# A change to a kernel

A Trainium2 kernel in raw Bass. Each change is traced through the code before it is run; then its result is given, and at the end why.

## The inputs

From the reference program:

~~~python
kernel_name = 'mk_dlrm_tower_d1_rec_r8_0ac960'
~~~

The reference program's inputs, by name, type and shape:

~~~text
dense_ctx: float32 [512, 16]
ids: int32 [512, 39]
tbl_0: float32 [125000, 16]
tbl_1: float32 [1250, 16]
tbl_2: float32 [12500, 16]
tbl_3: float32 [1000, 16]
tbl_4: float32 [1250, 16]
tbl_5: float32 [1250, 16]
tbl_6: float32 [1000, 16]
tbl_7: float32 [1000, 16]
tbl_8: float32 [12500, 16]
tbl_9: float32 [1000, 16]
tbl_10: float32 [12500, 16]
tbl_11: float32 [12500, 16]
tbl_12: float32 [125000, 16]
tbl_13: float32 [12500, 16]
tbl_14: float32 [1250, 16]
tbl_15: float32 [125000, 16]
tbl_16: float32 [12500, 16]
tbl_17: float32 [1000, 16]
tbl_18: float32 [12500, 16]
tbl_19: float32 [125000, 16]
tbl_20: float32 [1000, 16]
tbl_21: float32 [12500, 16]
tbl_22: float32 [12500, 16]
tbl_23: float32 [1250, 16]
tbl_24: float32 [125000, 16]
tbl_25: float32 [12500, 16]
tbl_26: float32 [1000, 16]
tbl_27: float32 [1000, 16]
tbl_28: float32 [12500, 16]
tbl_29: float32 [1250, 16]
tbl_30: float32 [1250, 16]
tbl_31: float32 [125000, 16]
tbl_32: float32 [1000, 16]
tbl_33: float32 [125000, 16]
tbl_34: float32 [12500, 16]
tbl_35: float32 [125000, 16]
tbl_36: float32 [1250, 16]
tbl_37: float32 [1000, 16]
tbl_38: float32 [125000, 16]
W_top1: float32 [272, 512]
b_top1: float32 [512]
W_top2: float32 [512, 256]
b_top2: float32 [256]
W_top3: float32 [256, 1]
L0_rec_w0: float32 [39, 39, 128]
L0_rec_w1: float32 [39, 64, 128]
L0_rec_w2: float32 [39, 64, 128]
L0_rec_b0: float32 [128]
L0_rec_b1: float32 [128]
L0_rec_b2: float32 [128]
~~~

## The kernel

This version passes the check below. Parts that the changes do not touch are left out, as marked.

~~~python
import concourse.bass as bass
from concourse import mybir
from contextlib import ExitStack
BATCH, FIELDS, DIM = 512, 39, 16
PART = 128
OUT = 128
KEEP = OUT // 2
SUB = 32
N = DIM * SUB
CHUNKS = BATCH // SUB
BY = PART // SUB
GATHERS = -(-FIELDS // BY)
ROT = FIELDS // 2 + 1
ROT_PER_TILE = PART // FIELDS
T0 = -(-ROT // ROT_PER_TILE)
TURN = FIELDS + 1
ROWS0 = ROT_PER_TILE * TURN
LAST0 = (ROT - (T0 - 1) * ROT_PER_TILE) * TURN
T1 = -(-FIELDS // 2)
SKEW = 11
LAST = T1 - 1
TIMES = 5
LINES = TIMES * FIELDS
GT = 2
G0 = -(-T0 // GT)
G1 = T1 // GT
SPLIT = {0: (1,), 1: (2, 4, 6, 8), 2: (2, 5, 8)}
GROUPS = {0: G0, 1: G1, 2: G1}
WHOLE_SLOTS = 4
RAW_SLOTS = 2
PART_SLOTS = 4
LAG = 2
SECTION = 4
SECTIONS = T1 // SECTION
STORES = 2 * BY
FOLDS = 3
FIRST_ROWS, FIRST_KEPT = 11, 2
H1, H2, DENSE = 512, 256, 16
DENSE_AT = (0, 32, 64)
DENSE_ROWS = DENSE_AT[-1] + DENSE
def tiles_of(layer, g):
    return range(GT * g, min(T0 if layer == 0 else T1 - 1, GT * g + GT))
def whole_tiles(layer):
    return [t for g in range(GROUPS[layer]) if g not in SPLIT[layer] for t in tiles_of(layer, g)]
def split_tiles(layer):
    return [t for g in SPLIT[layer] for t in tiles_of(layer, g)]
def tower(nc, A, fields, out):
    fp32, fp32r, i32 = mybir.dt.float32, mybir.dt.float32r, mybir.dt.int32
    ALU, ACT = mybir.AluOpType, mybir.ActivationFunctionType
    RELU = ACT.Relu
    with ExitStack() as ctx:
        def sb(name, shape, dt=fp32):
            return ctx.enter_context(nc.sbuf_tensor(name, shape, dt))
        def bank(name):
            return ctx.enter_context(nc.psum_tensor(name, [PART, N], fp32))
        def sem(name):
            return ctx.enter_context(nc.semaphore(name))
        W = {n: len(whole_tiles(n)) for n in range(3)}
        P0, P1, P2 = (len(split_tiles(n)) for n in range(3))
        PARTS = P0 + P1 + P2 + 2
        w = [sb(f"w{n}", [PART, W[n], OUT]) for n in range(3)]
        w_high = sb("w_high", [PART, PARTS, OUT], fp32r)
        w_low = sb("w_low", [PART, PARTS, OUT], fp32r)
        wt3 = sb("wt3", [PART, H2 // PART])
        bias = sb("bias", [PART, 3])
        bt1 = sb("bt1", [PART, H1 // PART])
        bt2 = sb("bt2", [PART, H2 // PART])
        ident = sb("ident", [PART, PART])
        ids_all = sb("ids_all", [PART, CHUNKS, GATHERS], i32)
        base = sb("base", [PART, GATHERS], i32)
        rows_all = sb("rows_all", [PART, CHUNKS, GATHERS], i32)
        emb = [sb(f"emb{n}", [PART, GATHERS * DIM]) for n in range(2)]
        xt = sb("xt", [PART, 2, PART])
        rot = sb("rot", [PART, T0, N])
        rep = sb("rep", [ROWS0, N])
        bc = [sb(f"bc{n}", [PART, T1, N]) for n in range(2)]
        whole = sb("whole", [PART, WHOLE_SLOTS, GT, N])
        raw = sb("raw", [PART, RAW_SLOTS, GT, N])
        high = sb("high", [PART, PART_SLOTS, GT, N], fp32r)
        low = sb("low", [PART, PART_SLOTS, GT, N], fp32r)
        stack_raw = sb("stack_raw", [PART, N])
        stack = sb("stack", [PART, N], fp32r)
        direct = [sb("direct01", [PART, N]), sb("direct2", [PART, N])]
        halves = [sb(f"sum{n}", [PART, n * SUB]) for n in (8, 4, 2)]
        logits = sb("logits", [PART, 2, BATCH])
        dense = sb("dense", [PART, BATCH // PART, DENSE_ROWS])
        dense_parts = sb("dense_parts", [DENSE_ROWS, BATCH], fp32r)
        rows = bc[1][:, :, :].rearrange("p a n -> p (a n)").rearrange("p (t s) -> p t s", s=OUT)
        to_split = rows[:, 0:PARTS, :]
# ... lines 90 to 92 left out
        wt1_parts = w_high[0:DENSE_ROWS, 0:H1 // OUT, :]
        wt2 = bc[0][:, 3:5, :].rearrange("p a (b n) -> p (a b) n", n=H2)
        h1 = whole[:, 0:2].rearrange("p a b n -> p (a b) n")
        h2 = whole[:, 2]
        y = whole[0:1, 3, 0]
        z = [bank(f"z{n}") for n in range(3)]
        xk = [bank(f"xk{n}") for n in range(2)]
        tp = bank("tp")
        top = [bank(f"top{n}") for n in range(2)]
        left0 = top[1][0:ROWS0, :]
        h1_banks = (top[0], top[1], tp, z[0])
        ids_in = sem("ids_in")
        w0_in = sem("w0_in")
        split_in = sem("split_in")
# ... lines 107 to 116 left out
        gathered = [sem(f"gathered{n}") for n in range(2)]
        transposed = sem("transposed")
        xt_ready = sem("xt_ready")
# ... lines 120 to 122 left out
        rot_first = sem("rot_first")
        rot_rest = sem("rot_rest")
        bc_in = [[sem(f"bc_in{b}_{n}") for n in range(SECTIONS)] for b in range(2)]
        whole_ready = sem("whole_ready")
        whole_free = sem("whole_free")
        raw_ready = sem("raw_ready")
        high_ready = sem("high_ready")
        low_ready = sem("low_ready")
        parts_free = sem("parts_free")
        stack_ready = sem("stack_ready")
        stack_high = sem("stack_high")
        stack_low = sem("stack_low")
        stack_free = sem("stack_free")
        x_ready = [sem(f"x_ready{n}") for n in range(2)]
        d_ready = [sem(f"d_ready{n}") for n in range(3)]
# ... lines 138 to 142 left out
        dense_high = sem("dense_high")
        top_high = sem("top_high")
        top_parts = sem("top_parts")
        dense_ready = sem("dense_ready")
        h1_done = sem("h1_done")
        h1_ready = sem("h1_ready")
# ... lines 149 to 154 left out
        CHUNK_ROWS = LINES * N
        ROWS = (ROWS0, PART, PART)
        PHASES = range(1, CHUNKS)
        IN = range(CHUNKS)
        STEPS = [(0, 0), (1, 0), (0, 1), (2, 0), (0, 2), (1, 1)]
        STEPS += [(layer, p + 2 - layer) for p in PHASES for layer in range(3) if p + 2 - layer in IN]
        EACH = [(layer, c, g) for layer, c in STEPS for g in range(GROUPS[layer])]
        WHOLE_NO = {x: n for n, x in enumerate(x for x in EACH if x[2] not in SPLIT[x[0]])}
        SPLIT_NO = {x: n for n, x in enumerate(x for x in EACH if x[2] in SPLIT[x[0]])}
        STACK_NO = {x: n for n, x in enumerate(x for x in STEPS if x[0])}
        FOLDED = [(0, 0), (1, 0), (0, 1), (0, 2), (1, 1)]
        FOLDED += [x for p in range(1, CHUNKS + 1) for x in ((2, p - 1), (0, p + 2), (1, p + 1)) if x[1] in IN]
        FOLD_NO = {x: n for n, x in enumerate(FOLDED)}
        PART_AT = {(layer, t): n for n, (layer, t) in enumerate((m, t) for m in range(3) for t in split_tiles(m))}
        WHOLE_AT = {(m, t): n for m in range(3) for n, t in enumerate(whole_tiles(m))}
        def wholes_to(layer, c, g):
            return max(WHOLE_NO[layer, c, h] for h in range(g + 1) if h not in SPLIT[layer]) + 1
        def splits_to(layer, c, g):
            return max(SPLIT_NO[layer, c, h] for h in range(g + 1) if h in SPLIT[layer]) + 1
        def layer0_read(engine, c):
            engine.wait_ge(whole_ready, wholes_to(0, c, G0 - 1))
            engine.wait_ge(raw_ready, splits_to(0, c, G0 - 1))
        def store_rows(queue, c, part):
            at, turns, again = c * CHUNK_ROWS, GATHERS * N, FIELDS * N
            first, width = (0, PART) if part == 0 else (PART // DIM, (GATHERS - PART // DIM) * DIM)
            for f in range(BY):
                if part and f == BY - 1:
                    width = (FIELDS - f * GATHERS - first) * DIM
                queue.dma_start(bass.AP(fields.tensor, at + f * turns + first * N, [[SUB, width], [again, TIMES], [1, SUB]]),
                                xt[0:width, part, None, f * SUB:(f + 1) * SUB].to_broadcast([width, TIMES, SUB])).then_inc(stored, 16)
        @block.sync
        def _(sp):
# ... lines 187 to 193 left out
            def store(c):
                sp.wait_ge(xt_ready, 2 * (c + 1))
                store_rows(sp, c, 0)
                if c:
                    store_rows(sp, c, 1)
                sp.wait_ge(stored, (c + 1) * 16 * STORES)
            def load_rotations(c):
                at = c * CHUNK_ROWS
                if c > 1:
                    sp.wait_ge(left_ready, c - 1)
                elif c:
                    layer0_read(sp, 0)
                for r in range(ROT_PER_TILE):
                    src = bass.AP(fields.tensor, at, [[N, TURN], [1, N]])
                    sp.dma_start(rep[r * TURN:(r + 1) * TURN, :], src).then_inc(rep_in, 16)
                if c > 1:
                    layer0_read(sp, c - 1)
                for first, last, arrived in ((0, GT, rot_first), (GT, T0, rot_rest)):
                    src = bass.AP(fields.tensor, at + first * ROT_PER_TILE * N, [[N, PART], [ROT_PER_TILE * N, last - first], [1, N]])
                    sp.dma_start(rot[:, first:last, :], src).then_inc(arrived, 16)
            def load_broadcasts(c, sections=range(SECTIONS)):
                at, b = c * CHUNK_ROWS, c % 2
                if c == 1:
                    sp.wait_ge(w0_ready, 2)
                    sp.wait_ge(w_high_ready, 2)
                    sp.wait_ge(w_low_ready, 2)
                for n in sections:
                    first, end = SECTION * n, min(LAST, SECTION * (n + 1))
                    if c >= 2:
                        g = (end - 1) // GT
                        sp.wait_ge(whole_ready, wholes_to(2, c - 2, g))
                        if g >= SPLIT[2][0]:
                            sp.wait_ge(raw_ready, splits_to(2, c - 2, g))
                    src = bass.AP(fields.tensor, at + (SKEW * first % FIELDS) * N, [[N, PART], [SKEW * N, end - first], [1, N]])
                    sp.dma_start(bc[b][:, first:end, :], src).then_inc(bc_in[b][n], 16)
                if SECTIONS - 1 not in sections:
                    return
                if c >= 2:
                    sp.wait_ge(stack_ready, STACK_NO[2, c - 2] + 1)
                for half in range(2):
                    src = bass.AP(fields.tensor, at + (SKEW * LAST % FIELDS) * N, [[N, KEEP], [1, N]])
                    sp.dma_start(bc[b][half * KEEP:(half + 1) * KEEP, LAST, :], src).then_inc(bc_in[b][SECTIONS - 1], 16)
# ... lines 236 to 246 left out
                    store(c)
                    load_rotations(c)
                load_broadcasts(c - 1)
            sp.wait_ge(whole_ready, wholes_to(2, CHUNKS - 2, G1 - 1))
            sp.wait_ge(raw_ready, splits_to(2, CHUNKS - 2, G1 - 1))
            sp.wait_ge(stack_ready, STACK_NO[2, CHUNKS - 2] + 1)
            sp.dma_start(wt1[:, :, :], A["W_top1"][0:2 * OUT, :].rearrange("(t p) n -> p t n", p=PART)).then_inc(top_in, 16)
            for row in DENSE_AT:
# ... lines 255 to 260 left out
        def _(pool):
# ... lines 262 to 266 left out
            pool.wait_ge(ids_in, 32)
            pool.tensor_tensor(rows_all[:, :, :], ids_all[:, :, :], base[:, None, :].to_broadcast([PART, CHUNKS, GATHERS]), ALU.add).then_inc(rows_ready, 1)
            pool.wait_ge(rows_ready, 1)
            def gather(c):
                if c >= 2:
                    pool.wait_ge(transposed, c - 1)
                for j in range(GATHERS):
                    pool.indirect_dma_start(emb[c % 2][:, j * DIM:(j + 1) * DIM], None, A["tables"],
                                            bass.IndirectOffsetOnAxis(rows_all[:, c, j:j + 1], 0)).then_inc(gathered[c % 2], 16)
            def landed(c):
                pool.wait_ge(gathered[c % 2], (c // 2 + 1) * 16 * GATHERS)
            issued = {"folds": 0, "stacks": 0}
            def own_done():
                if issued["folds"]:
                    pool.wait_ge(folded, FOLDS * issued["folds"])
                if issued["stacks"]:
                    pool.wait_ge(stack_low, issued["stacks"])
            def stack_part(layer, c):
                own_done()
                pool.wait_ge(stack_high, STACK_NO[layer, c] + 1)
                pool.tensor_tensor(stack[KEEP:PART, :], stack_raw[KEEP:PART, :], stack[KEEP:PART, :], ALU.subtract).then_inc(stack_low, 1)
                issued["stacks"] += 1
            def fold(layer, c):
                n = FOLDS * FOLD_NO[layer, c]
                part = (slice(0, KEEP), slice(KEEP, PART), slice(0, PART))[layer]
                column = layer // 2
                src, width = direct[column], N // 2
                own_done()
                pool.wait_ge(d_ready[layer], c + 1)
                pool.tensor_tensor(halves[0][part, :], src[part, 0:width], src[part, width:2 * width], ALU.add).then_inc(d_free[layer], 1)
                pool.wait_ge(d_free[layer], c + 1)
                pool.tensor_tensor(halves[1][part, :], halves[0][part, 0:width // 2], halves[0][part, width // 2:width], ALU.add).then_inc(folded, 1)
                pool.wait_ge(folded, n + 1)
                pool.tensor_tensor(halves[2][part, :], halves[1][part, 0:width // 4], halves[1][part, width // 4:width // 2], ALU.add).then_inc(folded, 1)
                pool.wait_ge(folded, n + 2)
                pool.tensor_tensor(logits[part, column, c * SUB:(c + 1) * SUB], halves[2][part, 0:SUB], halves[2][part, SUB:2 * SUB], ALU.add).then_inc(folded, 1)
                issued["folds"] += 1
            for c in range(3):
                gather(c)
            landed(1)
            landed(2)
            fold(0, 0)
            stack_part(1, 0)
            own_done()
            gather(3)
            landed(3)
            fold(1, 0)
            fold(0, 1)
            stack_part(2, 0)
            own_done()
            gather(4)
            landed(4)
            stack_part(1, 1)
            fold(0, 2)
            fold(1, 1)
            for p in range(1, CHUNKS + 1):
                if p + 4 in IN:
                    own_done()
                    gather(p + 4)
                    landed(p + 4)
                fold(2, p - 1)
                if p + 1 in IN:
                    stack_part(1, p + 1)
                if p + 2 in IN:
                    fold(0, p + 2)
                if p + 1 in IN:
                    fold(1, p + 1)
# ... lines 334 to 336 left out
        def _(act):
# ... lines 338 to 347 left out
            def turned(c):
                act.wait_ge(transposed, c + 1)
                if c:
                    act.wait_ge(stored, c * 16 * STORES)
                rest = GATHERS * DIM - PART
                act.activation(xt[:, 0, :], tp[:, 0:PART], ACT.Copy).then_inc(xt_ready, 1)
                act.activation(xt[0:rest, 1, :], tp[0:rest, PART:2 * PART], ACT.Copy).then_inc(xt_ready, 1)
            def left_factor(c):
                act.wait_ge(rep_in, (c + 1) * 16 * ROT_PER_TILE)
                layer0_read(act, c - 1)
                act.activation(left0, rep[:, :], ACT.Copy).then_inc(left_ready, 1)
            def high_part(layer, c, g):
                k, m = SPLIT_NO[layer, c, g], ROWS[layer]
                act.wait_ge(raw_ready, k + 1)
                if k >= PART_SLOTS:
                    act.wait_ge(parts_free, k + 1 - PART_SLOTS)
                act.activation(high[0:m, k % PART_SLOTS], raw[0:m, k % RAW_SLOTS], ACT.Copy).then_inc(high_ready, 1)
            def stack_part(layer, c):
                n = STACK_NO[layer, c]
                act.wait_ge(stack_ready, n + 1)
                if n:
                    act.wait_ge(stack_free, n)
                act.activation(stack[:, :], stack_raw[:, :], ACT.Copy).then_inc(stack_high, 1)
            def kept(layer):
                for half in range(2):
                    act.activation(xk[layer][half * KEEP:(half + 1) * KEEP, :], z[layer][0:KEEP, :], RELU, bias=bias[0:KEEP, layer:layer + 1]).then_inc(x_ready[layer], 1)
            def layer0_out(c):
                act.wait_ge(whole_free, wholes_to(0, c, G0 - 1))
                if c:
                    act.wait_ge(d_free[0], c)
                else:
                    kept(0)
                act.activation(direct[0][0:KEEP, :], z[0][KEEP:OUT, :], RELU, bias=bias[KEEP:OUT, 0:1]).then_inc(d_ready[0], 1)
                if c:
                    act.wait_ge(stack_ready, STACK_NO[1, c - 1] + 1)
                    kept(0)
            def layer1_direct(c):
                act.wait_ge(stack_free, STACK_NO[1, c] + 1)
                if c:
                    act.wait_ge(d_free[1], c)
                act.activation(direct[0][KEEP:OUT, :], z[1][KEEP:OUT, :], RELU, bias=bias[KEEP:OUT, 1:2]).then_inc(d_ready[1], 1)
            def layer1_kept(c):
                if c:
                    act.wait_ge(stack_ready, STACK_NO[2, c - 1] + 1)
                kept(1)
            def layer2_out(c):
                act.wait_ge(stack_free, STACK_NO[2, c] + 1)
                if c:
                    act.wait_ge(d_free[2], c)
                act.activation(direct[1][:, :], z[2][:, :], RELU, bias=bias[:, 2:3]).then_inc(d_ready[2], 1)
            act.wait_ge(small_in, 48)
            act.wait_ge(dense_t, 1)
            act.activation(dense_parts[:, :], top[0][0:DENSE_ROWS, :], ACT.Copy).then_inc(dense_high, 1)
            act.wait_ge(w0_ready, 2)
            act.activation(w_high[0:ROWS0, 0:P0, :], to_split[0:ROWS0, 0:P0, :], ACT.Copy).then_inc(w_high_ready, 1)
            act.wait_ge(split_in, 16)
            act.activation(w_high[:, P0:PARTS, :], to_split[:, P0:PARTS, :], ACT.Copy).then_inc(w_high_ready, 1)
            turned(0)
            act.wait_ge(xt_ready, 2)
            store_rows(act, 0, 1)
            turned(1)
            for g in SPLIT[0]:
                high_part(0, 0, g)
            layer0_out(0)
            for g in SPLIT[1]:
                high_part(1, 0, g)
            stack_part(1, 0)
            left_factor(1)
            layer1_direct(0)
            layer1_kept(0)
            for g in SPLIT[0]:
                high_part(0, 1, g)
            turned(2)
            high_part(2, 0, SPLIT[2][0])
            layer0_out(1)
            for g in SPLIT[2][1:]:
                high_part(2, 0, g)
            stack_part(2, 0)
            left_factor(2)
            for g in SPLIT[0]:
                high_part(0, 2, g)
            high_part(1, 1, SPLIT[1][0])
            turned(3)
            for g in SPLIT[1][1:]:
                high_part(1, 1, g)
            stack_part(1, 1)
            left_factor(3)
            layer0_out(2)
            for p in range(1, CHUNKS + 1):
                if p + 2 in IN:
                    for g in SPLIT[0]:
                        high_part(0, p + 2, g)
                if p == 1:
                    layer1_direct(1)
                    layer1_kept(1)
# ... lines 443 to 445 left out
                    act.activation(wt1_parts, wt1_dense, ACT.Copy).then_inc(top_high, 1)
                layer2_out(p - 1)
                if p + 1 in IN:
                    high_part(1, p + 1, SPLIT[1][0])
                if p + 3 in IN:
                    turned(p + 3)
                if p + 1 in IN:
                    for g in SPLIT[1][1:]:
                        high_part(1, p + 1, g)
                    stack_part(1, p + 1)
                if p + 2 in IN:
                    layer0_out(p + 2)
                if p in IN:
                    high_part(2, p, SPLIT[2][0])
                if p + 1 in IN:
                    layer1_direct(p + 1)
                if p in IN:
                    for g in SPLIT[2][1:]:
                        high_part(2, p, g)
                if p + 3 in IN:
                    left_factor(p + 3)
                if p in IN:
# ... lines 468 to 471 left out
            act.wait_ge(whole_free, len(WHOLE_NO))
            for m in range(H1 // PART):
                act.wait_ge(h1_done, m + 1)
                act.activation(h1[:, m, :], h1_banks[m][:, :], RELU, bias=bt1[:, m:m + 1]).then_inc(h1_ready, 1)
            for m in range(H2 // PART):
                act.wait_ge(h2_done, m + 1)
                act.activation(h2[:, m, :], z[1 + m][:, :], RELU, bias=bt2[:, m:m + 1]).then_inc(h2_ready, 1)
# ... lines 479 to 481 left out
        def _(dve):
# ... lines 483 to 490 left out
            nc.vector.tensor_tensor(w_low[:, P0:PARTS, :], to_split[:, P0:PARTS, :], w_high[:, P0:PARTS, :], ALU.subtract).then_inc(w_low_ready, 1)
            lower = slice(DENSE_AT[1], DENSE_AT[1] + DENSE)
            dve.wait_ge(dense_high, 1)
            nc.vector.tensor_tensor(dense_parts[lower, :], top[0][lower, :], dense_parts[lower, :], ALU.subtract).then_inc(dense_ready, 1)
            pending = []
            def low_part(layer, c, g):
                k, m = SPLIT_NO[layer, c, g], ROWS[layer]
                dve.wait_ge(high_ready, k + 1)
                nc.vector.tensor_tensor(low[0:m, k % PART_SLOTS], raw[0:m, k % RAW_SLOTS], high[0:m, k % PART_SLOTS], ALU.subtract).then_inc(low_ready, 1)
            def lows(age):
                for x in pending:
                    x[0] += 1
                while pending and pending[0][0] >= age:
                    low_part(*pending.pop(0)[1])
            def product(layer, c, g, left, right):
                m = ROWS[layer]
                if g in SPLIT[layer]:
                    k = SPLIT_NO[layer, c, g]
                    if k >= RAW_SLOTS:
                        dve.wait_ge(low_ready, k + 1 - RAW_SLOTS)
                    nc.vector.tensor_tensor(raw[0:m, k % RAW_SLOTS], left, right, ALU.mult).then_inc(raw_ready, 1)
                    pending.append([-1, (layer, c, g)])
                else:
                    n = WHOLE_NO[layer, c, g]
                    if n >= WHOLE_SLOTS:
                        dve.wait_ge(whole_free, n + 1 - WHOLE_SLOTS)
                    tiles = tiles_of(layer, g)
                    rows = LAST0 if layer == 0 and T0 - 1 in tiles else m
                    nc.vector.tensor_tensor(whole[0:rows, n % WHOLE_SLOTS, 0:len(tiles)], left, right, ALU.mult).then_inc(whole_ready, 1)
# ... lines 520 to 558 left out
        def _(pe):
            def transposes(c):
                pe.wait_ge(gathered[c % 2], (c // 2 + 1) * 16 * GATHERS)
                if c:
                    pe.wait_ge(xt_ready, 2 * c)
                nc.tensor.transpose(tp[:, 0:PART], emb[c % 2][:, 0:PART], ident[:, :])
                rest = GATHERS * DIM - PART
                nc.tensor.transpose(tp[0:rest, PART:2 * PART], emb[c % 2][:, PART:PART + rest], ident[:, :]).then_inc(transposed, 1)
            def split_group(layer, c, g):
                k, m = SPLIT_NO[layer, c, g], ROWS[layer]
                pe.wait_ge(low_ready, k + 1)
                for u, t in enumerate(tiles_of(layer, g)):
                    n, out_z = PART_AT[layer, t], z[layer][:, :]
                    nc.tensor.matmul(out_z, w_high[0:m, n, :], high[0:m, k % PART_SLOTS, u], start=False, stop=False)
                    nc.tensor.matmul(out_z, w_low[0:m, n, :], high[0:m, k % PART_SLOTS, u], start=False, stop=False)
                    ins = nc.tensor.matmul(out_z, w_high[0:m, n, :], low[0:m, k % PART_SLOTS, u], start=False, stop=False)
                ins.then_inc(parts_free, 1)
            def whole_group(layer, c, g):
                k = WHOLE_NO[layer, c, g]
                pe.wait_ge(whole_ready, k + 1)
                for u, t in enumerate(tiles_of(layer, g)):
                    m = LAST0 if layer == 0 and t == T0 - 1 else ROWS[layer]
                    ins = nc.tensor.matmul(z[layer][:, :], w[layer][0:m, WHOLE_AT[layer, t], :], whole[0:m, k % WHOLE_SLOTS, u],
                                           start=(t == 0), stop=(layer == 0 and t == T0 - 1))
                ins.then_inc(whole_free, 1)
            def stacked(layer, c):
                n = PARTS - 3 + layer
                pe.wait_ge(stack_low, STACK_NO[layer, c] + 1)
                nc.tensor.matmul(z[layer][:, :], w_high[:, n, :], stack[:, :], start=False, stop=False)
                nc.tensor.matmul(z[layer][:, :], w_low[:, n, :], stack[:, :], start=False, stop=True).then_inc(stack_free, 1)
            def keep_busy(times):
                for _ in range(times):
                    nc.tensor.matmul(top[0][:, :], ident[:, :], w[1][:, 0:N // OUT, :], start=True, stop=True)
            def one_layer(layer, c):
                if c:
                    pe.wait_ge(d_ready[layer], c)
                    if layer < 2:
                        pe.wait_ge(x_ready[layer], 2 * c)
                for g in range(GROUPS[layer]):
                    if g in SPLIT[layer]:
                        split_group(layer, c, g)
                    else:
                        whole_group(layer, c, g)
                    if (layer, c, g) == (0, 0, 0):
                        transposes(1)
                if layer:
                    stacked(layer, c)
            pe.wait_ge(ident_ready, 1)
            pe.wait_ge(dense_in, 48)
            for j in range(BATCH // PART):
                ins = nc.tensor.transpose(top[0][0:DENSE_ROWS, j * PART:(j + 1) * PART], dense[:, j, :], ident[:, :])
            ins.then_inc(dense_t, 1)
            transposes(0)
            pe.wait_ge(w0_ready, 2)
# ... lines 613 to 627 left out
            pe.wait_ge(x_ready[0], 2 * CHUNKS)
            pe.wait_ge(d_ready[0], CHUNKS)
            for m in range(H1 // PART):
                nc.tensor.matmul(h1_banks[m][:, :], wt1_parts[:, m, :], dense_parts[:, :], start=True, stop=False)
            for at, width, last in ((0, BATCH - SUB, False), (BATCH - SUB, SUB, True)):
                pe.wait_ge(folded, FOLDS * (FOLD_NO[2, CHUNKS - 1 if last else CHUNKS - 2] + 1))
                if not last:
# ... lines 635 to 655 left out
def kernel(**inputs):
# ... lines 657 to 692 left out
    for name, a in given.items():
        arrays["in_" + name] = a
        aps[name] = nc.dram_tensor("in_" + name, a.shape, _mybir.dt.from_np(a.dtype), kind="ExternalInput").ap()
    fields = nc.dram_tensor("fields", (CHUNKS * LINES * N,), _mybir.dt.float32).ap()
    out = nc.dram_tensor("out_y", (BATCH, 1), _mybir.dt.float32, kind="ExternalOutput").ap()
# ... lines 698 to 701 left out
~~~

## The check

Each version is built for the chip and then run in the instruction-level simulator with its race detector on. The run must end, and the outputs must be finite and agree with the reference within bounds. A version can fail by a data race, a semaphore race, a deadlock, NaN or inf, wrong values, a read of memory that it has not written, or a refusal by the build. The simulator fills memory that was never written with NaN and refuses most reads of bytes that still belong to an earlier tile.

## Change 1, to the kernel above

~~~diff
--- before.py
+++ after.py
@@ -24,13 +24,15 @@
 GT = 2
 G0 = -(-T0 // GT)
 G1 = T1 // GT
-SPLIT = {0: (1,), 1: (2, 4, 6, 8), 2: (2, 5, 8)}
 GROUPS = {0: G0, 1: G1, 2: G1}
+KIND = {0: "vwww", 1: "gvwgvwwvww", 2: "gvwgvwwvww"}
+TAKEN = {0: (1, 0, 2, 3), 1: (2, 1, 0, 5, 4, 3, 6, 8, 7, 9), 2: (2, 1, 0, 5, 4, 3, 6, 8, 7, 9)}
 WHOLE_SLOTS = 4
 RAW_SLOTS = 2
-PART_SLOTS = 4
+PART_SLOTS = {"v": 2, "g": 2}
 LAG = 2
 SECTION = 4
+EARLY = 3
 SECTIONS = T1 // SECTION
 STORES = 2 * BY
 FOLDS = 3
@@ -40,10 +42,12 @@
 DENSE_ROWS = DENSE_AT[-1] + DENSE
 def tiles_of(layer, g):
     return range(GT * g, min(T0 if layer == 0 else T1 - 1, GT * g + GT))
+def groups_of(layer, kind):
+    return [g for g in range(GROUPS[layer]) if KIND[layer][g] in kind]
 def whole_tiles(layer):
-    return [t for g in range(GROUPS[layer]) if g not in SPLIT[layer] for t in tiles_of(layer, g)]
+    return [t for g in groups_of(layer, "w") for t in tiles_of(layer, g)]
 def split_tiles(layer):
-    return [t for g in SPLIT[layer] for t in tiles_of(layer, g)]
+    return [t for g in groups_of(layer, "vg") for t in tiles_of(layer, g)]
 def tower(nc, A, fields, out):
     fp32, fp32r, i32 = mybir.dt.float32, mybir.dt.float32r, mybir.dt.int32
     ALU, ACT = mybir.AluOpType, mybir.ActivationFunctionType
@@ -68,7 +72,7 @@
         ident = sb("ident", [PART, PART])
         ids_all = sb("ids_all", [PART, CHUNKS, GATHERS], i32)
         base = sb("base", [PART, GATHERS], i32)
-        rows_all = sb("rows_all", [PART, CHUNKS, GATHERS], i32)
+        rows_all = ids_all
         emb = [sb(f"emb{n}", [PART, GATHERS * DIM]) for n in range(2)]
         xt = sb("xt", [PART, 2, PART])
         rot = sb("rot", [PART, T0, N])
@@ -76,14 +80,14 @@
         bc = [sb(f"bc{n}", [PART, T1, N]) for n in range(2)]
         whole = sb("whole", [PART, WHOLE_SLOTS, GT, N])
         raw = sb("raw", [PART, RAW_SLOTS, GT, N])
-        high = sb("high", [PART, PART_SLOTS, GT, N], fp32r)
-        low = sb("low", [PART, PART_SLOTS, GT, N], fp32r)
+        high = {k: sb(f"high_{k}", [PART, PART_SLOTS[k], GT, N], fp32r) for k in "vg"}
+        low = {k: sb(f"low_{k}", [PART, PART_SLOTS[k], GT, N], fp32r) for k in "vg"}
         stack_raw = sb("stack_raw", [PART, N])
         stack = sb("stack", [PART, N], fp32r)
         direct = [sb("direct01", [PART, N]), sb("direct2", [PART, N])]
         halves = [sb(f"sum{n}", [PART, n * SUB]) for n in (8, 4, 2)]
         logits = sb("logits", [PART, 2, BATCH])
-        dense = sb("dense", [PART, BATCH // PART, DENSE_ROWS])
+        dense = logits[:, :, :].rearrange("p a b -> p (a b)")[:, 0:BATCH // PART * DENSE_ROWS].rearrange("p (j r) -> p j r", r=DENSE_ROWS)
         dense_parts = sb("dense_parts", [DENSE_ROWS, BATCH], fp32r)
         rows = bc[1][:, :, :].rearrange("p a n -> p (a n)").rearrange("p (t s) -> p t s", s=OUT)
         to_split = rows[:, 0:PARTS, :]
@@ -97,10 +101,11 @@
         y = whole[0:1, 3, 0]
         z = [bank(f"z{n}") for n in range(3)]
         xk = [bank(f"xk{n}") for n in range(2)]
-        tp = bank("tp")
-        top = [bank(f"top{n}") for n in range(2)]
-        left0 = top[1][0:ROWS0, :]
-        h1_banks = (top[0], top[1], tp, z[0])
+        left = bank("left")
+        raw_bank = ctx.enter_context(nc.psum_tensor("raw_bank", [PART, GT, N], fp32))
+        left0 = left[0:ROWS0, :]
+        dense_bank = raw_bank[:, 0]
+        h1_banks = (raw_bank[:, 0], left[:, :], raw_bank[:, 1], z[0][:, :])
         ids_in = sem("ids_in")
         w0_in = sem("w0_in")
         split_in = sem("split_in")
@@ -125,10 +130,10 @@
         bc_in = [[sem(f"bc_in{b}_{n}") for n in range(SECTIONS)] for b in range(2)]
         whole_ready = sem("whole_ready")
         whole_free = sem("whole_free")
-        raw_ready = sem("raw_ready")
-        high_ready = sem("high_ready")
-        low_ready = sem("low_ready")
-        parts_free = sem("parts_free")
+        raw_ready = {k: sem(f"raw_ready_{k}") for k in "vg"}
+        high_ready = {k: sem(f"high_ready_{k}") for k in "vg"}
+        low_ready = {k: sem(f"low_ready_{k}") for k in "vg"}
+        parts_free = {k: sem(f"parts_free_{k}") for k in "vg"}
         stack_ready = sem("stack_ready")
         stack_high = sem("stack_high")
         stack_low = sem("stack_low")
@@ -159,21 +164,25 @@
         STEPS = [(0, 0), (1, 0), (0, 1), (2, 0), (0, 2), (1, 1)]
         STEPS += [(layer, p + 2 - layer) for p in PHASES for layer in range(3) if p + 2 - layer in IN]
         EACH = [(layer, c, g) for layer, c in STEPS for g in range(GROUPS[layer])]
-        WHOLE_NO = {x: n for n, x in enumerate(x for x in EACH if x[2] not in SPLIT[x[0]])}
-        SPLIT_NO = {x: n for n, x in enumerate(x for x in EACH if x[2] in SPLIT[x[0]])}
+        NO = {k: {x: n for n, x in enumerate(x for x in EACH if KIND[x[0]][x[2]] == k)} for k in "wvg"}
+        WHOLE_NO = NO["w"]
         STACK_NO = {x: n for n, x in enumerate(x for x in STEPS if x[0])}
         FOLDED = [(0, 0), (1, 0), (0, 1), (0, 2), (1, 1)]
         FOLDED += [x for p in range(1, CHUNKS + 1) for x in ((2, p - 1), (0, p + 2), (1, p + 1)) if x[1] in IN]
         FOLD_NO = {x: n for n, x in enumerate(FOLDED)}
         PART_AT = {(layer, t): n for n, (layer, t) in enumerate((m, t) for m in range(3) for t in split_tiles(m))}
         WHOLE_AT = {(m, t): n for m in range(3) for n, t in enumerate(whole_tiles(m))}
-        def wholes_to(layer, c, g):
-            return max(WHOLE_NO[layer, c, h] for h in range(g + 1) if h not in SPLIT[layer]) + 1
-        def splits_to(layer, c, g):
-            return max(SPLIT_NO[layer, c, h] for h in range(g + 1) if h in SPLIT[layer]) + 1
+        def wholes_to(layer, c):
+            return max(WHOLE_NO[layer, c, h] for h in groups_of(layer, "w")) + 1
+        def multiplied(engine, layer, c, g):
+            for kind, ready in (("w", whole_ready), ("v", raw_ready["v"]), ("g", raw_ready["g"])):
+                done = [NO[kind][layer, c, h] for h in groups_of(layer, kind) if h <= g]
+                if done:
+                    engine.wait_ge(ready, max(done) + 1)
+        def turn_bank(c):
+            return z[1] if c == 3 else z[2]
         def layer0_read(engine, c):
-            engine.wait_ge(whole_ready, wholes_to(0, c, G0 - 1))
-            engine.wait_ge(raw_ready, splits_to(0, c, G0 - 1))
+            multiplied(engine, 0, c, G0 - 1)
         def store_rows(queue, c, part):
             at, turns, again = c * CHUNK_ROWS, GATHERS * N, FIELDS * N
             first, width = (0, PART) if part == 0 else (PART // DIM, (GATHERS - PART // DIM) * DIM)
@@ -220,10 +229,7 @@
                 for n in sections:
                     first, end = SECTION * n, min(LAST, SECTION * (n + 1))
                     if c >= 2:
-                        g = (end - 1) // GT
-                        sp.wait_ge(whole_ready, wholes_to(2, c - 2, g))
-                        if g >= SPLIT[2][0]:
-                            sp.wait_ge(raw_ready, splits_to(2, c - 2, g))
+                        multiplied(sp, 2, c - 2, (end - 1) // GT)
                     src = bass.AP(fields.tensor, at + (SKEW * first % FIELDS) * N, [[N, PART], [SKEW * N, end - first], [1, N]])
                     sp.dma_start(bc[b][:, first:end, :], src).then_inc(bc_in[b][n], 16)
                 if SECTIONS - 1 not in sections:
@@ -247,8 +253,7 @@
                     store(c)
                     load_rotations(c)
                 load_broadcasts(c - 1)
-            sp.wait_ge(whole_ready, wholes_to(2, CHUNKS - 2, G1 - 1))
-            sp.wait_ge(raw_ready, splits_to(2, CHUNKS - 2, G1 - 1))
+            multiplied(sp, 2, CHUNKS - 2, G1 - 1)
             sp.wait_ge(stack_ready, STACK_NO[2, CHUNKS - 2] + 1)
             sp.dma_start(wt1[:, :, :], A["W_top1"][0:2 * OUT, :].rearrange("(t p) n -> p t n", p=PART)).then_inc(top_in, 16)
             for row in DENSE_AT:
@@ -267,14 +272,16 @@
             pool.wait_ge(ids_in, 32)
             pool.tensor_tensor(rows_all[:, :, :], ids_all[:, :, :], base[:, None, :].to_broadcast([PART, CHUNKS, GATHERS]), ALU.add).then_inc(rows_ready, 1)
             pool.wait_ge(rows_ready, 1)
-            def gather(c):
+            def gather(c, columns=range(GATHERS)):
                 if c >= 2:
                     pool.wait_ge(transposed, c - 1)
-                for j in range(GATHERS):
+                for j in columns:
                     pool.indirect_dma_start(emb[c % 2][:, j * DIM:(j + 1) * DIM], None, A["tables"],
                                             bass.IndirectOffsetOnAxis(rows_all[:, c, j:j + 1], 0)).then_inc(gathered[c % 2], 16)
             def landed(c):
                 pool.wait_ge(gathered[c % 2], (c // 2 + 1) * 16 * GATHERS)
+            def landed_early(c):
+                pool.wait_ge(gathered[c % 2], (c // 2 * GATHERS + EARLY) * 16)
             issued = {"folds": 0, "stacks": 0}
             def own_done():
                 if issued["folds"]:
@@ -286,6 +293,13 @@
                 pool.wait_ge(stack_high, STACK_NO[layer, c] + 1)
                 pool.tensor_tensor(stack[KEEP:PART, :], stack_raw[KEEP:PART, :], stack[KEEP:PART, :], ALU.subtract).then_inc(stack_low, 1)
                 issued["stacks"] += 1
+            def low_part(layer, c, i):
+                k, m = NO["g"][layer, c, groups_of(layer, "g")[i]], ROWS[layer]
+                pool.wait_ge(high_ready["g"], k + 1)
+                pool.tensor_tensor(low["g"][0:m, k % PART_SLOTS["g"]], raw[0:m, k % RAW_SLOTS], high["g"][0:m, k % PART_SLOTS["g"]], ALU.subtract).then_inc(low_ready["g"], 1)
+            def low_parts(layer, c):
+                for i in range(len(groups_of(layer, "g"))):
+                    low_part(layer, c, i)
             def fold(layer, c):
                 n = FOLDS * FOLD_NO[layer, c]
                 part = (slice(0, KEEP), slice(KEEP, PART), slice(0, PART))[layer]
@@ -306,27 +320,41 @@
             landed(1)
             landed(2)
             fold(0, 0)
+            low_parts(1, 0)
             stack_part(1, 0)
             own_done()
             gather(3)
             landed(3)
             fold(1, 0)
+            low_parts(2, 0)
             fold(0, 1)
             stack_part(2, 0)
             own_done()
-            gather(4)
+            gather(4, range(EARLY))
+            landed_early(4)
+            low_parts(1, 1)
+            stack_part(1, 1)
+            own_done()
+            gather(4, range(EARLY, GATHERS))
             landed(4)
-            stack_part(1, 1)
             fold(0, 2)
             fold(1, 1)
             for p in range(1, CHUNKS + 1):
                 if p + 4 in IN:
                     own_done()
-                    gather(p + 4)
-                    landed(p + 4)
+                    gather(p + 4, range(EARLY))
+                    landed_early(p + 4)
                 fold(2, p - 1)
                 if p + 1 in IN:
+                    low_parts(1, p + 1)
+                if p + 4 in IN:
+                    own_done()
+                    gather(p + 4, range(EARLY, GATHERS))
+                    landed(p + 4)
+                if p + 1 in IN:
                     stack_part(1, p + 1)
+                if p in IN:
+                    low_parts(2, p)
                 if p + 2 in IN:
                     fold(0, p + 2)
                 if p + 1 in IN:
@@ -350,18 +378,22 @@
                 if c:
                     act.wait_ge(stored, c * 16 * STORES)
                 rest = GATHERS * DIM - PART
-                act.activation(xt[:, 0, :], tp[:, 0:PART], ACT.Copy).then_inc(xt_ready, 1)
-                act.activation(xt[0:rest, 1, :], tp[0:rest, PART:2 * PART], ACT.Copy).then_inc(xt_ready, 1)
+                turn = turn_bank(c)
+                act.activation(xt[:, 0, :], turn[:, 0:PART], ACT.Copy).then_inc(xt_ready, 1)
+                act.activation(xt[0:rest, 1, :], turn[0:rest, PART:2 * PART], ACT.Copy).then_inc(xt_ready, 1)
             def left_factor(c):
                 act.wait_ge(rep_in, (c + 1) * 16 * ROT_PER_TILE)
                 layer0_read(act, c - 1)
                 act.activation(left0, rep[:, :], ACT.Copy).then_inc(left_ready, 1)
-            def high_part(layer, c, g):
-                k, m = SPLIT_NO[layer, c, g], ROWS[layer]
-                act.wait_ge(raw_ready, k + 1)
-                if k >= PART_SLOTS:
-                    act.wait_ge(parts_free, k + 1 - PART_SLOTS)
-                act.activation(high[0:m, k % PART_SLOTS], raw[0:m, k % RAW_SLOTS], ACT.Copy).then_inc(high_ready, 1)
+            def high_parts(layer, c, first=0, end=GATHERS):
+                for g in groups_of(layer, "vg")[first:end]:
+                    kind = KIND[layer][g]
+                    k, m, slots = NO[kind][layer, c, g], ROWS[layer], PART_SLOTS[kind]
+                    src = raw_bank[0:m] if kind == "v" else raw[0:m, k % RAW_SLOTS]
+                    act.wait_ge(raw_ready[kind], k + 1)
+                    if k >= slots:
+                        act.wait_ge(parts_free[kind], k + 1 - slots)
+                    act.activation(high[kind][0:m, k % slots], src, ACT.Copy).then_inc(high_ready[kind], 1)
             def stack_part(layer, c):
                 n = STACK_NO[layer, c]
                 act.wait_ge(stack_ready, n + 1)
@@ -372,7 +404,7 @@
                 for half in range(2):
                     act.activation(xk[layer][half * KEEP:(half + 1) * KEEP, :], z[layer][0:KEEP, :], RELU, bias=bias[0:KEEP, layer:layer + 1]).then_inc(x_ready[layer], 1)
             def layer0_out(c):
-                act.wait_ge(whole_free, wholes_to(0, c, G0 - 1))
+                act.wait_ge(whole_free, wholes_to(0, c))
                 if c:
                     act.wait_ge(d_free[0], c)
                 else:
@@ -397,7 +429,7 @@
                 act.activation(direct[1][:, :], z[2][:, :], RELU, bias=bias[:, 2:3]).then_inc(d_ready[2], 1)
             act.wait_ge(small_in, 48)
             act.wait_ge(dense_t, 1)
-            act.activation(dense_parts[:, :], top[0][0:DENSE_ROWS, :], ACT.Copy).then_inc(dense_high, 1)
+            act.activation(dense_parts[:, :], dense_bank[0:DENSE_ROWS, :], ACT.Copy).then_inc(dense_high, 1)
             act.wait_ge(w0_ready, 2)
             act.activation(w_high[0:ROWS0, 0:P0, :], to_split[0:ROWS0, 0:P0, :], ACT.Copy).then_inc(w_high_ready, 1)
             act.wait_ge(split_in, 16)
@@ -406,37 +438,29 @@
             act.wait_ge(xt_ready, 2)
             store_rows(act, 0, 1)
             turned(1)
-            for g in SPLIT[0]:
-                high_part(0, 0, g)
+            high_parts(0, 0)
             layer0_out(0)
-            for g in SPLIT[1]:
-                high_part(1, 0, g)
+            high_parts(1, 0)
             stack_part(1, 0)
             left_factor(1)
             layer1_direct(0)
             layer1_kept(0)
-            for g in SPLIT[0]:
-                high_part(0, 1, g)
+            high_parts(0, 1)
             turned(2)
-            high_part(2, 0, SPLIT[2][0])
+            high_parts(2, 0, 0, 2)
             layer0_out(1)
-            for g in SPLIT[2][1:]:
-                high_part(2, 0, g)
+            high_parts(2, 0, 2)
             stack_part(2, 0)
             left_factor(2)
-            for g in SPLIT[0]:
-                high_part(0, 2, g)
-            high_part(1, 1, SPLIT[1][0])
+            high_parts(0, 2)
             turned(3)
-            for g in SPLIT[1][1:]:
-                high_part(1, 1, g)
+            high_parts(1, 1)
             stack_part(1, 1)
             left_factor(3)
             layer0_out(2)
             for p in range(1, CHUNKS + 1):
                 if p + 2 in IN:
-                    for g in SPLIT[0]:
-                        high_part(0, p + 2, g)
+                    high_parts(0, p + 2)
                 if p == 1:
                     layer1_direct(1)
                     layer1_kept(1)
@@ -446,22 +470,22 @@
                     act.activation(wt1_parts, wt1_dense, ACT.Copy).then_inc(top_high, 1)
                 layer2_out(p - 1)
                 if p + 1 in IN:
-                    high_part(1, p + 1, SPLIT[1][0])
+                    high_parts(1, p + 1, 0, 2)
                 if p + 3 in IN:
                     turned(p + 3)
                 if p + 1 in IN:
-                    for g in SPLIT[1][1:]:
-                        high_part(1, p + 1, g)
+                    high_parts(1, p + 1, 2)
                     stack_part(1, p + 1)
+                if p in IN:
+                    high_parts(2, p, 0, 2)
                 if p + 2 in IN:
                     layer0_out(p + 2)
                 if p in IN:
-                    high_part(2, p, SPLIT[2][0])
+                    high_parts(2, p, 2, 3)
                 if p + 1 in IN:
                     layer1_direct(p + 1)
                 if p in IN:
-                    for g in SPLIT[2][1:]:
-                        high_part(2, p, g)
+                    high_parts(2, p, 3)
                 if p + 3 in IN:
                     left_factor(p + 3)
                 if p in IN:
@@ -472,7 +496,7 @@
             act.wait_ge(whole_free, len(WHOLE_NO))
             for m in range(H1 // PART):
                 act.wait_ge(h1_done, m + 1)
-                act.activation(h1[:, m, :], h1_banks[m][:, :], RELU, bias=bt1[:, m:m + 1]).then_inc(h1_ready, 1)
+                act.activation(h1[:, m, :], h1_banks[m], RELU, bias=bt1[:, m:m + 1]).then_inc(h1_ready, 1)
             for m in range(H2 // PART):
                 act.wait_ge(h2_done, m + 1)
                 act.activation(h2[:, m, :], z[1 + m][:, :], RELU, bias=bt2[:, m:m + 1]).then_inc(h2_ready, 1)
@@ -491,12 +515,12 @@
             nc.vector.tensor_tensor(w_low[:, P0:PARTS, :], to_split[:, P0:PARTS, :], w_high[:, P0:PARTS, :], ALU.subtract).then_inc(w_low_ready, 1)
             lower = slice(DENSE_AT[1], DENSE_AT[1] + DENSE)
             dve.wait_ge(dense_high, 1)
-            nc.vector.tensor_tensor(dense_parts[lower, :], top[0][lower, :], dense_parts[lower, :], ALU.subtract).then_inc(dense_ready, 1)
+            nc.vector.tensor_tensor(dense_parts[lower, :], dense_bank[lower, :], dense_parts[lower, :], ALU.subtract).then_inc(dense_ready, 1)
             pending = []
             def low_part(layer, c, g):
-                k, m = SPLIT_NO[layer, c, g], ROWS[layer]
-                dve.wait_ge(high_ready, k + 1)
-                nc.vector.tensor_tensor(low[0:m, k % PART_SLOTS], raw[0:m, k % RAW_SLOTS], high[0:m, k % PART_SLOTS], ALU.subtract).then_inc(low_ready, 1)
+                k, m, slots = NO["v"][layer, c, g], ROWS[layer], PART_SLOTS["v"]
+                dve.wait_ge(high_ready["v"], k + 1)
+                nc.vector.tensor_tensor(low["v"][0:m, k % slots], raw_bank[0:m], high["v"][0:m, k % slots], ALU.subtract).then_inc(low_ready["v"], 1)
             def lows(age):
                 for x in pending:
                     x[0] += 1
@@ -504,12 +528,14 @@
                     low_part(*pending.pop(0)[1])
             def product(layer, c, g, left, right):
                 m = ROWS[layer]
-                if g in SPLIT[layer]:
-                    k = SPLIT_NO[layer, c, g]
+                if KIND[layer][g] == "v":
+                    nc.vector.tensor_tensor(raw_bank[0:m], left, right, ALU.mult).then_inc(raw_ready["v"], 1)
+                    pending.append([-1, (layer, c, g)])
+                elif KIND[layer][g] == "g":
+                    k = NO["g"][layer, c, g]
                     if k >= RAW_SLOTS:
-                        dve.wait_ge(low_ready, k + 1 - RAW_SLOTS)
-                    nc.vector.tensor_tensor(raw[0:m, k % RAW_SLOTS], left, right, ALU.mult).then_inc(raw_ready, 1)
-                    pending.append([-1, (layer, c, g)])
+                        dve.wait_ge(low_ready["g"], k + 1 - RAW_SLOTS)
+                    nc.vector.tensor_tensor(raw[0:m, k % RAW_SLOTS], left, right, ALU.mult).then_inc(raw_ready["g"], 1)
                 else:
                     n = WHOLE_NO[layer, c, g]
                     if n >= WHOLE_SLOTS:
@@ -561,25 +587,33 @@
                 pe.wait_ge(gathered[c % 2], (c // 2 + 1) * 16 * GATHERS)
                 if c:
                     pe.wait_ge(xt_ready, 2 * c)
-                nc.tensor.transpose(tp[:, 0:PART], emb[c % 2][:, 0:PART], ident[:, :])
+                if c == 3:
+                    pe.wait_ge(x_ready[1], 2)
+                    pe.wait_ge(d_ready[1], 1)
+                elif c > 3:
+                    pe.wait_ge(d_ready[2], c - 3)
+                turn = turn_bank(c)
+                nc.tensor.transpose(turn[:, 0:PART], emb[c % 2][:, 0:PART], ident[:, :])
                 rest = GATHERS * DIM - PART
-                nc.tensor.transpose(tp[0:rest, PART:2 * PART], emb[c % 2][:, PART:PART + rest], ident[:, :]).then_inc(transposed, 1)
+                nc.tensor.transpose(turn[0:rest, PART:2 * PART], emb[c % 2][:, PART:PART + rest], ident[:, :]).then_inc(transposed, 1)
             def split_group(layer, c, g):
-                k, m = SPLIT_NO[layer, c, g], ROWS[layer]
-                pe.wait_ge(low_ready, k + 1)
+                kind, m = KIND[layer][g], ROWS[layer]
+                k, slots = NO[kind][layer, c, g], PART_SLOTS[kind]
+                pe.wait_ge(low_ready[kind], k + 1)
                 for u, t in enumerate(tiles_of(layer, g)):
                     n, out_z = PART_AT[layer, t], z[layer][:, :]
-                    nc.tensor.matmul(out_z, w_high[0:m, n, :], high[0:m, k % PART_SLOTS, u], start=False, stop=False)
-                    nc.tensor.matmul(out_z, w_low[0:m, n, :], high[0:m, k % PART_SLOTS, u], start=False, stop=False)
-                    ins = nc.tensor.matmul(out_z, w_high[0:m, n, :], low[0:m, k % PART_SLOTS, u], start=False, stop=False)
-                ins.then_inc(parts_free, 1)
+                    first = t == GT * TAKEN[layer][0]
+                    nc.tensor.matmul(out_z, w_high[0:m, n, :], high[kind][0:m, k % slots, u], start=first, stop=False)
+                    nc.tensor.matmul(out_z, w_low[0:m, n, :], high[kind][0:m, k % slots, u], start=False, stop=False)
+                    ins = nc.tensor.matmul(out_z, w_high[0:m, n, :], low[kind][0:m, k % slots, u], start=False, stop=False)
+                ins.then_inc(parts_free[kind], 1)
             def whole_group(layer, c, g):
                 k = WHOLE_NO[layer, c, g]
                 pe.wait_ge(whole_ready, k + 1)
                 for u, t in enumerate(tiles_of(layer, g)):
                     m = LAST0 if layer == 0 and t == T0 - 1 else ROWS[layer]
                     ins = nc.tensor.matmul(z[layer][:, :], w[layer][0:m, WHOLE_AT[layer, t], :], whole[0:m, k % WHOLE_SLOTS, u],
-                                           start=(t == 0), stop=(layer == 0 and t == T0 - 1))
+                                           start=(t == GT * TAKEN[layer][0]), stop=(layer == 0 and t == T0 - 1))
                 ins.then_inc(whole_free, 1)
             def stacked(layer, c):
                 n = PARTS - 3 + layer
@@ -588,25 +622,29 @@
                 nc.tensor.matmul(z[layer][:, :], w_low[:, n, :], stack[:, :], start=False, stop=True).then_inc(stack_free, 1)
             def keep_busy(times):
                 for _ in range(times):
-                    nc.tensor.matmul(top[0][:, :], ident[:, :], w[1][:, 0:N // OUT, :], start=True, stop=True)
+                    nc.tensor.matmul(z[1][:, :], ident[:, :], w[1][:, 0:N // OUT, :], start=True, stop=True)
             def one_layer(layer, c):
                 if c:
                     pe.wait_ge(d_ready[layer], c)
                     if layer < 2:
                         pe.wait_ge(x_ready[layer], 2 * c)
-                for g in range(GROUPS[layer]):
-                    if g in SPLIT[layer]:
+                if (layer, c) == (1, 1):
+                    pe.wait_ge(xt_ready, 8)
+                if layer == 2:
+                    pe.wait_ge(xt_ready, 2 * min(CHUNKS, c + 4) if c else 6)
+                for g in TAKEN[layer]:
+                    if KIND[layer][g] == "w":
+                        whole_group(layer, c, g)
+                    else:
                         split_group(layer, c, g)
-                    else:
-                        whole_group(layer, c, g)
-                    if (layer, c, g) == (0, 0, 0):
+                    if (layer, c, g) == (0, 0, TAKEN[0][0]):
                         transposes(1)
                 if layer:
                     stacked(layer, c)
             pe.wait_ge(ident_ready, 1)
             pe.wait_ge(dense_in, 48)
             for j in range(BATCH // PART):
-                ins = nc.tensor.transpose(top[0][0:DENSE_ROWS, j * PART:(j + 1) * PART], dense[:, j, :], ident[:, :])
+                ins = nc.tensor.transpose(dense_bank[0:DENSE_ROWS, j * PART:(j + 1) * PART], dense[:, j, :], ident[:, :])
             ins.then_inc(dense_t, 1)
             transposes(0)
             pe.wait_ge(w0_ready, 2)
@@ -628,7 +666,7 @@
             pe.wait_ge(x_ready[0], 2 * CHUNKS)
             pe.wait_ge(d_ready[0], CHUNKS)
             for m in range(H1 // PART):
-                nc.tensor.matmul(h1_banks[m][:, :], wt1_parts[:, m, :], dense_parts[:, :], start=True, stop=False)
+                nc.tensor.matmul(h1_banks[m], wt1_parts[:, m, :], dense_parts[:, :], start=True, stop=False)
             for at, width, last in ((0, BATCH - SUB, False), (BATCH - SUB, SUB, True)):
                 pe.wait_ge(folded, FOLDS * (FOLD_NO[2, CHUNKS - 1 if last else CHUNKS - 2] + 1))
                 if not last:
~~~

### Trace

1. Hunks in order.
- Constants: `SPLIT` becomes `KIND` and `TAKEN`; `PART_SLOTS` becomes 2 for "v" and 2 for "g"; `EARLY = 3`.
- Helpers: `groups_of`, `whole_tiles`, `split_tiles`.
- SBUF: `rows_all` aliases `ids_all`; `high`/`low` are split by kind; `dense` becomes a view of `logits`.
- PSUM: `tp` and `top` go; `left` and a two-bank `raw_bank` come; `h1_banks` is rebuilt.
- Semaphores: four become pairs.
- Numbering, `multiplied` and `turn_bank`; the SP waits use `multiplied`.
- Pool: gathers in two pieces, `low_parts` for "g".
- ACT: `turned` reads `z`; `high_parts` and its order.
- DVE: "v" goes to `raw_bank`, "g" to `raw`.
- PE: transposes into `z[2]`/`z[1]`, new order and start flags, `keep_busy` into `z[1]`, dense in `raw_bank`.

2. Constants by hand: T0=7, G0=4, T1=20, G1=10, ROWS0=120, LAST0=80. Split tiles: layer 0 has group 0 (2 tiles); layers 1 and 2 have groups 0,1,3,4,7 (10 each). PARTS = 2+10+10+2 = 24, and `to_split` takes 24 of 80 rows of `bc[1]`. `stacked` uses n = 22 and 23, the last two. Whole tiles are 5, 9, 9, so `keep_busy` still has its four in `w[1]`.

3. Space in SBUF bytes per partition. `w` 11776; `w_high`+`w_low` 24576; `bc` 81920; `high`+`low` 32768; `whole` 16384; `rot` 14336; `raw` 8192; `direct` 4096; `logits` 4096; `rep`, `stack_raw`, `stack`, `dense_parts` 8192; `halves` 1792; `emb` 1280; `xt` 1024; `ids_all` 640; `ident` 512; the small ones 84. The sum is 211668, against about 208 KiB usable. About 1.1 KiB remains, more than rounding of the small tensors needs. Lines 90 to 92 are left out, but the passing code's own total is only 1152 bytes lower. PSUM: 3+2+1+2 = 8 banks, exactly full.

4. Operands. A "v" product writes `raw_bank[0:m]`, fp32 in PSUM, from VectorE; `low_part` takes `raw_bank` and SBUF `high`, one PSUM input. Both are legal under the Trainium skill's PSUM page (4-byte writes, at most one PSUM tensor input). Pool's `low_part` touches only `raw`, `high["g"]`, `low["g"]`, all SBUF, so the GpSimd rule holds.

5. Aliases. `rows_all` is an in-place add after `ids_in` 32, and gathers follow `rows_ready`. `dense` over `logits`: the first `logits` write is `fold(0, 0)`, behind `d_ready[0]`, which ACT raises after `act.wait_ge(dense_t, 1)`, and that follows the PE reads. Closed.

6. Is `raw_bank`, now a single slot, overwritten early? `product` for "v" has lost its `low_ready` wait. The DVE loop is left out (`layer0` and `fields_layer`); the numbering gives g ascending. With `pending` starting at -1, LAG 2 and ages advancing after each product, v1 reaches age 2 at g3, so `low_part` of v1 is issued before v4; v4's before v7; v7's by the next layer's first product; layer 0's v0 after w2. `low_part` waits `high_ready["v"]`, so ACT's read is finished before the next product. What remains is DVE's own read followed by DVE's own write. The Trainium skill's Vector page says the next op does not start until the pipe empties; its warning concerns read-after-write, whereas this is write-after-read. The read-after-write of `raw_bank` passes through `raw_ready` and `high_ready`. It is ordered, with some residual doubt about the race detector.

7. "g" buffers. DVE writes `raw` slot k%2 after `low_ready["g"] >= k-1`, i.e. Pool has read item k-2, itself behind ACT's `high_ready`. ACT rewrites `high["g"]` after `parts_free["g"] >= k-1`, and Pool's write of `low["g"]` sits behind that ACT copy. PE's TAKEN visits g as 0,3, v as 1,4,7 and w as 2,5,6,8,9, all ascending, so every count maps to the right item.

8. Start flags. Layer 0 starts at t=2 (group 1, whole); layers 1 and 2 at t=4 (group 2, whole). `first` in `split_group` never fires. `stop` stays at t=6, taken last in layer 0; `layer0_out` waiting only on `whole_free` is enough, since matmuls complete in program order and group 3 comes after group 0.

9. Transposes in `z`. c=0,1,2 use `z[2]`; layer (2,0) waits `xt_ready` 6, the copies of all three. c=3 uses `z[1]` after `x_ready[1]` 2 and `d_ready[1]` 1 (both reads of layer (1,0)), and (1,1) waits `xt_ready` 8. For c=p+3, `d_ready[2] >= p` means `layer2_out(p-1)` has read `z[2]`; (2,p) then waits 2(p+4), capped at 32 for p≥12. No overlap remains. The PE schedule is left out, but ACT issues `turned(p+3)` before the rest of (1,p+1)'s high parts, so the transposes must already precede that layer. `keep_busy` into `z[1]` is called only in omitted lines; no printed line puts it amid a live `z[1]`.

10. Deadlock, middle phase p. ACT runs (0,p+2), `layer2_out(p-1)`, (1,p+1) g0 and v1, `turned(p+3)`, the rest, `stack_part`, (2,p) g0 and v1, `layer0_out(p+2)`, g3, `layer1_direct(p+1)`, v4 and v7. Pool runs the early gather, `fold(2,p-1)`, `low_parts(1,p+1)`, the other gathers, `stack_part(1,p+1)`, `low_parts(2,p)`, then folds. `fold(2,p-1)` needs `layer2_out(p-1)`, ahead of everything Pool then waits on. `turned(p+3)` needs chunk p+3, landed in Pool's loop p-1. Pool's (2,p) g3 waits ACT past `layer0_out(p+2)`, whose `d_free[0]` p+2 comes from `fold(0,p+1)`, one loop earlier. `layer1_direct(p+1)` needs `stack_free`, whose Pool part precedes `low_parts(2,p)`. No cycle.

11. Whole slots under the new PE order. In layer 2, DVE's w9 needs w2 free, taken first by PE. Layer 0's w1, w2, w3 need layer 2's w5, w6, w8; PE takes 8 before 7, so v7's low cannot block it. Layer 1's w2 needs layer 2's w9, behind v7, whose low DVE has already issued. Progress holds.

12. First trips. PE takes w1 of (0,0), then `transposes(1)`, which waits `xt_ready` 2 from `turned(0)`; ACT does `turned(1)` before `high_parts(0, 0)`, and PE needs v0 only afterwards. DVE's v0 into `raw_bank` follows its own dense subtraction, which waits `dense_high`. `gather(4)` completes before phase 1, where `turned(4)` sits. Does `landed_early(4)` match one value? (2·10+3)·16 = 368, with only three gathers of that chunk issued: unambiguous.

13. Last trip. h1 matmuls into `raw_bank` and `left` come after the layers on PE; (2,15)'s split groups waited on the last `low_ready["v"]`, so DVE and ACT have finished with `raw_bank`; `x_ready[0]` 32 closes `left`. SP's section waits go through `multiplied`, which includes "v" and "g" up to the group: section 0 (g=1) waits both.

14. Weighing: no fault found on the printed lines. The riskiest new access is the one-slot `raw_bank` write, closed by `dve.wait_ge(high_ready["v"], k + 1)` in the preceding `low_part` plus DVE order. Behind it come the omitted PE schedule and the thin SBUF margin. The forecast is a pass.

Verdict before the run: it passes the check (chance of passing: 75 in 100).

### Result

The version failed with a data race.

~~~text
RaceCondition: Single-core race (core 0)
WRITE(raw_bank) without proper synchronization with prior op READ(raw_bank) which is DVE instruction #5, but this WRITE is only synchronized with DVE instructions through #2.
Prior Instruction I-3036 : DVE TensorTensor wait:S[dense_high]>=1 out=[dt.float32r@dense_parts_set+16384:[[512, 16], [1, 512]]] in=[dt.float32@raw_bank_set+32768:[[1024, 16], [1, 512]], dt.float32r@dense_parts_set+16384:[[512, 16], [1, 512]]] op=AluOpType.subtract  update:S[dense_ready]++1
Current Instruction I-3039 : DVE TensorTensor wait:S[rot_first]>=16 out=[dt.float32@raw_bank_set:[[1024, 120], [1, 1024]]] in=[dt.float32@rot_set:[[3584, 120], [1, 1024]], dt.float32@rep_set:[[512, 120], [0, 2], [1, 512]]] op=AluOpType.mult  update:S[raw_ready_v]++1
~~~

## Trying a fix

The message sets DVE's dense subtraction, which reads `raw_bank` on 16 partitions, as DVE instruction #5, against the first "v" product, which writes 120 partitions of it. The write is synchronized only through #2: the change's "v" branch of `product` has no wait on a DVE read. The subtraction raises `dense_ready` to 1, and nothing in that branch waits for it. Later products repeat the slip: `low_part` k-1 reads `raw_bank` and raises `low_ready["v"]` to k, while its `high_ready` wait covers ACT's read alone. Queue order is no completion wait. The repair must supply both: `dense_ready` 1 for k = 0, otherwise `low_ready["v"]` k. The overwriting product is the right place, since a wait there leaves the intervening products free.

~~~diff
--- before.py
+++ after.py
@@ -530,4 +530,9 @@
                 m = ROWS[layer]
                 if KIND[layer][g] == "v":
+                    k = NO["v"][layer, c, g]
+                    if k:
+                        dve.wait_ge(low_ready["v"], k)
+                    else:
+                        dve.wait_ge(dense_ready, 1)
                     nc.vector.tensor_tensor(raw_bank[0:m], left, right, ALU.mult).then_inc(raw_ready["v"], 1)
                     pending.append([-1, (layer, c, g)])
~~~

Each write of `raw_bank` now waits for the last DVE read of it, and that read had waited for ACT's. A deadlock would need `low_part` k-1 to be issued after product k. The "v" groups lie at least three products apart against LAG 2, so it likely comes first, though the DVE loop is left out. A second fault may have been hidden, above all `keep_busy` into `z[1]` in the omitted PE schedule. A pass is more likely than not. Chance of passing: 77 in 100.

The patched version failed with a data race.

~~~text
RaceCondition: Serialization hazard (Pool instruction with Q7 core 4 reading SBUF partitions 64-79 then Pool instruction with Q7 core 0 reading SBUF partitions 64-79): the earlier instruction is Pool instruction #45 and engine Pool is only synchronized with Pool instructions through #43 when the current instruction issues; two Q7 cores both reading, or both writing, the same 16 SBUF partitions at the same time can corrupt data and hang the Pool engine (seen on trn2 hardware). Make the Pool engine wait for the earlier instruction's completion before it issues the current one.
Earlier instruction:
I-791 :  PL TensorTensor wait:S[high_ready_g]>=2 out=[dt.float32r@low_g_set+1024:[[2048, 128], [1, 1024]]] in=[dt.float32@raw_set+1024:[[2048, 128], [1, 1024]], dt.float32r@high_g_set+1024:[[2048, 128], [1, 1024]]] op=AluOpType.subtract  update:S[low_ready_g]++1
Current instruction:
[cut]
~~~

### A second try, on top of the first

The first try's cause and patch held: the `raw_bank` message is gone, and a second fault of the change shows. The earlier instruction, Pool #45, is the `low_part` that waits `high_ready["g"]` 2, starting at partition 0, so core 4 reads partitions 64-79. The current one is cut; it is likely `stack_part(1, 0)`, next after `low_parts(1, 0)`, whose operands start at `KEEP`, 64, so core 0 reads 64-79. Its `own_done` waits `folded` 3, which matches #43, but knows nothing of the two lows. The change added Pool work without entering it in `issued`. The mirror slip is `low_parts(2, ...)` after `fold(1, 0)` or `stack_part`, with no `own_done`. A repair must count lows in `own_done`, which covers every caller, and call it before each run of lows.

~~~diff
--- before.py
+++ after.py
@@ -283,5 +283,5 @@
             def landed_early(c):
                 pool.wait_ge(gathered[c % 2], (c // 2 * GATHERS + EARLY) * 16)
-            issued = {"folds": 0, "stacks": 0}
+            issued = {"folds": 0, "stacks": 0, "lows": 0}
             def own_done():
                 if issued["folds"]:
@@ -289,4 +289,6 @@
                 if issued["stacks"]:
                     pool.wait_ge(stack_low, issued["stacks"])
+                if issued["lows"]:
+                    pool.wait_ge(low_ready["g"], issued["lows"])
             def stack_part(layer, c):
                 own_done()
@@ -298,5 +300,7 @@
                 pool.wait_ge(high_ready["g"], k + 1)
                 pool.tensor_tensor(low["g"][0:m, k % PART_SLOTS["g"]], raw[0:m, k % RAW_SLOTS], high["g"][0:m, k % PART_SLOTS["g"]], ALU.subtract).then_inc(low_ready["g"], 1)
+                issued["lows"] += 1
             def low_parts(layer, c):
+                own_done()
                 for i in range(len(groups_of(layer, "g"))):
                     low_part(layer, c, i)
~~~

Pool now waits for its own lows before any fold, stack part or gather, and for folds and stacks before lows, so instructions starting at 0 and at 64 no longer overlap. The new waits name only Pool work already issued, in the order of `NO["g"]`, so they add no cross-engine cycle. Two lows of one call both start at 0 and keep the same cores. What remains is a fault later in the run, likely in the omitted PE lines around `z[1]`. Chance of passing: 80 in 100.

The patched version passed the check.

The pass bears out the two patches together, though no message named a later rewrite of `raw_bank`; no run tested the k = 0 branch, the later branch or the `own_done()` in `low_parts` alone, and the patched version was not run on a chip. The faults are cured and the change stays. Pool gives up some overlap: `own_done` now also waits for lows before gathers and before `fold(0, ...)`, which starts at partition 0 as they do. The forecasts' doubts about the omitted DVE and PE lines were guesses that brought no failure.

## Why change 1 failed

Two rules decide the case. By the race detector, a DVE write needs a wait or an explicit drain after an earlier DVE read of the same bytes; queue order does not count. Before the change, the wait on `low_ready` guarded each reuse of `raw`, and the dense read sat in `top[0]`, which no product wrote.

By the second message, Pool must not run two instructions at once that have two Q7 cores both reading, or both writing, the same 16 partitions. Cores are counted from the operand's start partition, so a "g" low, which covers 128 partitions from 0, clashes with work that starts at `KEEP`. Before the change, `own_done` covered folds and stack parts, and "g" lows did not exist.

For the dense pair only the checker objects, by the Trainium skill's Vector page. Its "held" model, which no vendor document describes, makes an instruction wait for all earlier ones when its SBUF input starts in another quadrant; here that moves from quadrant 1 to quadrant 0. In the later pairs the `raw_bank` operands all start at partition 0, and the DVE loop between them is left out, so the printed lines show no change of quadrant that would hold them.

The trace in hindsight. Steps 6 and 12 went wrong. Step 12 passed the exact pair with "DVE's v0 into `raw_bank` follows its own dense subtraction", which is issue order only. Step 6 raised the same question for `low_part` and closed it with the Vector page's pipe-empty sentence. The same passage adds that "A next op that is not held starts earlier", and the step skipped that. It also set write-after-read aside because the page's warning concerns read-after-write, so a missing rule served as a closing line.

Step 14 named the right access, but `dve.wait_ge(high_ready["v"], k + 1)` orders ACT's read, not DVE's own.

The second fault was missed as well. Step 7 checked the "g" buffers slot by slot and step 10 checked Pool for cycles, but neither compared start partitions between the new lows and their Pool neighbours, or asked what `own_done` counts. The diff added `low_parts` calls and left `issued` as it was.

Step 3's byte sum recounts correctly at 211668.

To carry over. When a slotted buffer shrinks to one slot or takes over another buffer's bank, check that a wait or an explicit drain orders each rewrite after the last read, even when both run on VectorE; the race detector does not accept queue order there. When Pool gains compute instructions, check that two whose different start partitions have two Q7 cores both reading, or both writing, the same 16 partitions cannot run at once.
